# A change to a kernel

A Trainium2 kernel in raw Bass for eight cores. Each change is traced through the code before it is run; then its result is given, and at the end why.

## The inputs

The reference program's inputs, by name, type and shape, before any split over the cores:

~~~text
L0_attn_hidden_states: float32 [2, 4096, 2048]
L0_attn_Wq: float32 [2048, 2048]
L0_attn_Wk: float32 [2048, 512]
L0_attn_Wv: float32 [2048, 512]
L0_attn_Wo: float32 [2048, 2048]
L0_ffn_gate_w: int32 [8192, 2048]
L0_ffn_gate_scale: float32 [8192]
L0_ffn_up_w: int32 [8192, 2048]
L0_ffn_up_scale: float32 [8192]
L0_ffn_down_w: int32 [2048, 8192]
L0_ffn_down_scale: float32 [2048]
~~~

## The kernel

This version passes the check below. Parts that the changes do not touch are left out, as marked.

~~~python
import contextlib
import numpy as np
import ml_dtypes
import concourse.bass as bass
import concourse.mybir as mybir
from concourse.bass_utils import run_bass_kernel_spmd
F32 = mybir.dt.float32
BF16 = mybir.dt.bfloat16
F16 = mybir.dt.float16
I32 = mybir.dt.int32
U16 = mybir.dt.uint16
AF = mybir.ActivationFunctionType
ALU = mybir.AluOpType
AX = mybir.AxisListType
B, S, D = 2, 4096, 2048
HQ, HKV, HD = 16, 4, 128
NCORES = 8
T = 1024
HALO = 512
TK = T + HALO
KC = D // 128
IC = 8192 // 128
NQT = T // 128
EPS = 1e-5
BIG = 1.0e30
HALF = 32
NP = IC // 2
HP = NP // 2
FIN = 12
NIT = HQ * NQT
NPR = 8
LAG = 13
PLAG = 11
NQU = 28
SB0 = 16512
KB = 1024
def build_nc():
    nc = bass.Bass("TRN2", target_bir_lowering=False)
    x_own = nc.dram_tensor("x_own", [KC, 128, T], F32, kind="ExternalInput")
    x_halo = nc.dram_tensor("x_halo", [128, KC * HALO], F32, kind="ExternalInput")
    x_res = nc.dram_tensor("x_res", [NQT, 128, D], F32, kind="ExternalInput")
    masks = nc.dram_tensor("masks", [128, 512], BF16, kind="ExternalInput")
    later = nc.dram_tensor("later", [128, 128], U16, kind="ExternalInput")
    parts = nc.dram_tensor("parts", [128, 1024], BF16, kind="ExternalInput")
    wq_os = nc.dram_tensor("wq_os", [HQ, 128, 2048], F32, kind="ExternalInput")
    wk_os = nc.dram_tensor("wk_os", [HKV, 128, 2048], F32, kind="ExternalInput")
    wv_ks = nc.dram_tensor("wv_ks", [KC, 128, 512], F32, kind="ExternalInput")
    wo_bs = nc.dram_tensor("wo_bs", [4, 128, HQ * 512], F32, kind="ExternalInput")
    wg_is = nc.dram_tensor("wg_is", [IC, 128, 2048], I32, kind="ExternalInput")
    wu_is = nc.dram_tensor("wu_is", [IC, 128, 2048], I32, kind="ExternalInput")
    wd_bs = nc.dram_tensor("wd_bs", [4, 16, 128, 2048], I32, kind="ExternalInput")
    gu_scl = nc.dram_tensor("gu_scl", [128, 128], F32, kind="ExternalInput")
    d_scl = nc.dram_tensor("d_scl", [128, D], F32, kind="ExternalInput")
    ident = nc.dram_tensor("ident", [128, 128], BF16, kind="ExternalInput")
    y1s = nc.dram_tensor("y1s", [NQT, 128, D], F32)
    y_out = nc.dram_tensor("y", [NQT, 128, D], F32, kind="ExternalOutput")
    def at(name, cols, dt, off):
        return nc.alloc_sbuf_tensor_at(name, [128, cols], dt, offset=SB0 + off)
# ... lines 59 to 80 left out
    yA, yC = at("yA", KC * 512, F16, 80 * KB), at("yC", KC * 512, F16, 96 * KB)
    yT3, yT2, yT4 = [at(n, 8 * 512, F16, o * KB) for n, o in (("yT3", 32), ("yT2", 48), ("yT4", 40))]
    y1b = [at(f"y1b{i}", D, F16, (112, 116, 40, 44)[i % 4] * KB) for i in range(8)]
    raw_off = [136, 140, 144, 148, 160, 164, 112, 116]
    raw = [at(f"raw{i}", 2048, F16, raw_off[i] * KB) for i in range(8)]
    cmb_off = [152, 154, 168, 170, 156, 158] + [172 + 2 * i for i in range(6)]
    cmb = [at(f"cmb{i}", 1024, F16, cmb_off[i] * KB) for i in range(12)]
    ra, rb, rc, rd = [[at(f"{n}_{m}", 512, F32, (o + 2 * m) * KB) for m in range(2)]
# ... lines 89 to 114 left out
    def hcols(c, a, n):
        return ht[c // 4][:, T * (c % 4) + a:T * (c % 4) + a + n]
    with contextlib.ExitStack() as ctx:
        ps = [ctx.enter_context(nc.psum_tensor(f"ps{i}", [128, 1024], F32)) for i in range(4)]
        def bank(b):
            return ps[b // 2][:, 512 * (b % 2):512 * (b % 2) + 512]
        def sem(name):
            return ctx.enter_context(nc.semaphore(name))
# ... lines 123 to 131 left out
        ld_gu = [sem(f"ld_gu{i}") for i in range(8)]
# ... lines 133 to 140 left out
        pe_wo, pe_m, pe_wd, pe_dt, pe_f = (sem("pe_wo"), sem("pe_m"), sem("pe_wd"), sem("pe_dt"), sem("pe_f"))
# ... lines 142 to 145 left out
        ve_wo, ve_bn, ve_ag, ve_eps, ve_rs, ve_nm, ve_y7 = (sem("ve_wo"), sem("ve_bn"), sem("ve_ag"), sem("ve_eps"),
                                                            sem("ve_rs"), sem("ve_nm"), sem("ve_y7"))
        ve_t3, ve_t2, ve_t4, ve_t1, ve_cw, ve_s = (sem("ve_t3"), sem("ve_t2"), sem("ve_t4"), sem("ve_t1"),
                                                   sem("ve_cw"), sem("ve_s"))
        ve_b, ve_u2, ve_u3, ve_c21, ve_u4, ve_c22, ve_c12 = (sem("ve_b"), sem("ve_u2"), sem("ve_u3"), sem("ve_c21"),
                                                             sem("ve_u4"), sem("ve_c22"), sem("ve_c12"))
        ve_h, ve_cd, ve_dx, ve_da, ve_cf = sem("ve_h"), sem("ve_cd"), sem("ve_dx"), sem("ve_da"), sem("ve_cf")
        ac_p, ac_exp, ac_q, ac_sd, ac_y1, ac_cw, ac_a, ac_sil, ac_yn = (
            sem("ac_p"), sem("ac_exp"), sem("ac_q"), sem("ac_sd"), sem("ac_y1"), sem("ac_cw"), sem("ac_a"),
            sem("ac_sil"), sem("ac_yn"))
# ... lines 156 to 159 left out
        def qunit(u):
            if u < 4:
                return u, 1
            return 4 + (u - 4) // 8 * 4 + u % 4, (u - 4) // 4 % 2
        Q2, Q3, Q1, Q4 = 0, 2, 4, 6
        def rslot(p, m, r):
            return 4 * (p % 2) + 2 * r + m
        def cslot(p, q, m):
            return (8 * p + q + m) % 12
        def cfree(e, p, k):
            c = 8 * p + k
            if c >= 12:
                q, kk = (c - 12) // 8, (c - 12) % 8
                e.wait_ge(pe_m, 14 * q + (4, 5, 6, 7, 10, 11, 12, 13)[kk] + 1)
            elif k in (2, 3) or c >= 6:
                e.wait_ge(pe_wo, 32)
        def wpos(b, j):
            if (b, j) == (0, 7):
                return 9
            if b == 1 and j < 2:
                return 7 + j
            return 8 * b + j
# ... lines 182 to 184 left out
        WA = 32
        NW = len(slabs)
        @block.tensor
        def _(t):
            def free(b, r):
                if r == 2 or r == 3:
                    t.wait_ge(ve_p, 8 * (r - 1) + b + 1)
                elif b % 2 == 0:
                    t.wait_ge(ve_p, (0, 4, 0, 0, 24)[r] + b // 2 + 1)
                else:
                    t.wait_ge(ac_p, (0, 4, 0, 0, 8)[r] + b // 2 + 1)
            for q in range(2):
                for k in range(8 * q, 8 * q + 8):
                    t.wait_ge(ld_xv[k], 32)
                    for j in range(8):
# ... lines 200 to 203 left out
                        if k == 8 * q + 7:
                            mm.then_inc(pe_p, 1)
                for g in range(HKV):
                    t.wait_ge(ld_wk[q][min(g, 2)], 16 if g < 2 else 32)
# ... lines 208 to 236 left out
            def values(m):
                g, qt = m // 8, m % 8
                t.wait_ge(ve_part, 2 * m + 2)
                if m >= 1:
                    t.wait_ge(ac_pv, m)
                for b in range(5):
                    vo = 512 * (qt + b) + 128 * g
                    mm = t.matmul(bank(6), vT[:, vo:vo + 128],
                                  pT[m % 3][:, 512 * b:512 * b + 512], start=(b == 0), stop=(b == 4))
                mm.then_inc(pe_pv, 1)
            def wo_tile(b, j):
                if j == 0 or (b, j) == (1, 2):
                    t.wait_ge(ld_wo[b % 2], (64, 128, 128)[b - 1])
                if b > 1:
                    t.wait_ge(ve_wo, wpos(b - 1, j) + 1)
                elif j < 4 or j == 7:
                    t.wait_ge(ac_exp, NIT)
                elif j < 6:
                    t.wait_ge(ve_wo, wpos(0, j + 2) + 1)
                else:
                    t.wait_ge(ac_pv, NIT // 4)
                for h in range(HQ):
                    mm = t.matmul(bank(j), attn[:, T * h + 128 * j:T * h + 128 * j + 128],
                                  wo[b % 2][:, 512 * h:512 * h + 512], start=(h == 0), stop=(h == HQ - 1))
                mm.then_inc(pe_wo, 1)
            t.wait_ge(ld_msk, 64)
            for n in range(NIT + 16):
                if n < NIT:
# ... lines 265 to 284 left out
                    if qt < 4:
                        mm = t.matmul(far, idn[:, :], msk[:, 0:128], start=False, stop=True)
                    mm.then_inc(pe_sc, 1)
                if n == NIT + 12:
                    wo_tile(1, 0)
                    wo_tile(1, 1)
                    values(NIT // 4 - 1)
                if n < 4 * NQU:
# ... lines 293 to 302 left out
                    if n % 4 == 3:
                        mm.then_inc(pe_q, 1)
                else:
                    j, part = (n - 4 * NQU) // 4, n % 4
                    if part == 0:
# ... lines 308 to 310 left out
                        else:
                            t.wait_ge(ve_wo, j - 1)
                    if part == 3:
                        t.wait_ge(ac_pv, 25 + j)
                    for h in range(4 * part, 4 * part + 4):
                        mm = t.matmul(bank(4 + j % 2), attn[:, T * h + 128 * j:T * h + 128 * j + 128],
                                      wo[0][:, 512 * h:512 * h + 512], start=(h == 0), stop=(h == HQ - 1))
                    if part == 3:
                        mm.then_inc(pe_wo, 1)
                if n >= LAG and n % 4 == LAG % 4 and n - LAG < NIT - 4:
                    values((n - LAG) // 4)
            for b in range(1, 4):
                for j in range(2 if b == 1 else 0, NQT):
                    wo_tile(b, j)
            def empty(p, x):
                if p % HP == 0 and x < 8:
                    if p == 0:
                        t.wait_ge(ve_wo, 24 + x + 1)
                    else:
                        t.wait_ge(ve_dx, 24 + x + 1)
                    return
                q, y = (14 * p + x - 8) // 14, (14 * p + x - 8) % 14
                reader = (ac_a, ve_b, ve_u2, ve_u3, ve_c21, ve_c22, ve_c12)[y // 2]
                t.wait_ge(reader, 2 * q + y % 2 + 1)
            def product(p, x, w, y):
                for k in range(8):
                    mm = t.matmul(bank((14 * p + x) % 8), w[:, 128 * k:128 * k + 128],
                                  y[:, 512 * k:512 * k + 512], start=(k == 0), stop=(k == 7))
                mm.then_inc(pe_m, 1)
            def pair(p):
                for m in range(2):
                    t.wait_ge(ac_cw, 2 * p + m + 1)
                    empty(p, m)
                    if p == 0 and m == 0:
                        for j in range(4):
                            t.wait_ge(ld_tr[j], 16)
                    product(p, m, raw[rslot(p, m, 0)][:, 0:1024], yA[:, 0:4096])
                for m in range(2):
                    empty(p, 2 + m)
                    product(p, 2 + m, raw[rslot(p, m, 0)][:, 1024:2048], yA[:, 4096:8192])
                for m in range(2):
                    t.wait_ge(ve_s, 8 * p + 2 + m + 1)
                    empty(p, 4 + m)
                    if p == 0 and m == 0:
                        t.wait_ge(ve_t2, 4)
                    product(p, 4 + m, cmb[cslot(p, Q2, m)], yT2)
                for m in range(2):
                    t.wait_ge(ve_s, 8 * p + 4 + m + 1)
                    empty(p, 6 + m)
                    if p == 0 and m == 0:
                        t.wait_ge(ve_t3, 4)
                    product(p, 6 + m, cmb[cslot(p, Q3, m)], yT3)
                for m in range(2):
                    t.wait_ge(ve_cw, 2 * p + m + 1)
                    empty(p, 8 + m)
                    if p == 0 and m == 0:
                        t.wait_ge(ve_t4, 1)
                    product(p, 8 + m, raw[rslot(p, m, 1)][:, 1024:2048], yT4)
                for m in range(2):
                    t.wait_ge(ve_s, 8 * p + m + 1)
                    empty(p, 10 + m)
                    if p == 0 and m == 0:
                        t.wait_ge(ve_t1, 1)
                    product(p, 10 + m, cmb[cslot(p, Q1, m)], yC[:, 0:4096])
                for m in range(2):
                    t.wait_ge(ve_s, 8 * p + 6 + m + 1)
                    empty(p, 12 + m)
                    if p == 0 and m == 0:
                        for j in range(4, NQT):
                            t.wait_ge(ld_tr[j], 16 if j < NQT - 1 else 32)
                    product(p, 12 + m, cmb[cslot(p, Q4, m)], yC[:, 4096:8192])
            def down(lo, hi, q):
                for d in range(lo, hi):
                    _, b, ss = stages[d]
                    for n, s in enumerate(ss):
                        w = first_slab[d] + n
                        t.wait_ge(ve_cd, w + 1)
                        if d == lo:
                            t.wait_ge(ve_h, 4 * (q - HP) + 4 + 8 * (s - 8 * lo // 4) + 8)
                        for j in range(8):
                            if n == 0:
                                if d > lo:
                                    t.wait_ge(ve_dx, 8 * (d - 1) + j + 1)
                                elif j < 2:
                                    t.wait_ge(ve_u3, 2 * q + j + 1)
                                elif j < 4:
                                    t.wait_ge(ve_c21, 2 * q + j - 1)
                                elif j < 6:
                                    t.wait_ge(ve_c22, 2 * q + j - 3)
                                else:
                                    t.wait_ge(ve_c12, 2 * q + j - 5)
                            for c in range(4):
                                mm = t.matmul(bank(j), hcols((4 * s + c) % HALF, 128 * j, 128),
                                              wd[w % 4][:, 512 * c:512 * c + 512],
                                              start=(n == 0 and c == 0), stop=(n == len(ss) - 1 and c == 3))
                            if n == len(ss) - 1:
                                mm.then_inc(pe_dt, 1)
                            if n < len(ss) - 1 and j == 7:
                                mm.then_inc(pe_wd, 1)
            for p in range(HP):
                pair(p)
            down(0, 4, HP - 1)
            for p in range(HP, NP):
                pair(p)
            down(4, 8, NP - 1)
            for j in range(NQT):
                for b in range(4):
                    for s in range(3):
                        if j == 0:
                            t.wait_ge(ve_cf, 3 * b + s + 1)
                        if s == 0:
                            if j < 2:
                                t.wait_ge(ve_dx, 56 + 4 * j + b + 1)
                            else:
                                t.wait_ge(ve_fx, 4 * (j - 2) + b + 1)
# ... lines 426 to 431 left out
                    if (j, b) == (NQT - 1, 3):
                        t.wait_ge(ve_fx, 25)
                        for q in range(2):
                            for c in range(FIN):
                                w = wdf[9 + c // 4][:, 512 * (c % 4) + 256 * q:512 * (c % 4) + 256 * q + 256]
                                mm = t.matmul(bank(7 - 7 * q)[:, 0:256],
                                              hcols(20 + c, 128 * j, 128), w, start=(c == 0), stop=(c == FIN - 1))
                            mm.then_inc(pe_f, 1)
                    else:
                        mm.then_inc(pe_f, 1)
        def slab_read(e, w):
            d, _, _ = slabs[w]
            if w == first_slab[d] + len(stages[d][2]) - 1:
                e.wait_ge(pe_dt, 8 * d + 8)
            else:
                e.wait_ge(pe_wd, w + 1 - d)
        @block.vector
        def _(v):
            def cen2(p, m):
                r = rslot(p, m, 1)
                v.wait_ge(ld_gu[r], 16 * (p // 2 + 1))
                v.tensor_scalar(raw[r][:, :], raw[r][:, :], -128.0, None, ALU.add).then_inc(ve_cw, 1)
            def quarter(p, m, i, k):
                return raw[rslot(p, m, i - 1)][:, 1024 * (k - 1):1024 * k]
            def sum1(p, m):
                v.wait_ge(ve_cw, 2 * p + m + 1)
                cfree(v, p, Q1 + m)
                if p > 0:
                    v.wait_ge(ve_s, 8 * p)
                v.tensor_tensor(cmb[cslot(p, Q1, m)][:, :], quarter(p, m, 2, 1), quarter(p, m, 2, 2),
                                ALU.add).then_inc(ve_s, 1)
            def sum2(p, m):
                v.wait_ge(ac_cw, 2 * p + m + 1)
                v.wait_ge(ve_s, 8 * p + m + 1)
                cfree(v, p, Q2 + m)
                v.tensor_tensor(cmb[cslot(p, Q2, m)][:, :], cmb[cslot(p, Q1, m)][:, :], quarter(p, m, 1, 1),
                                ALU.subtract).then_inc(ve_s, 1)
            def sum3(p, m):
                cfree(v, p, Q3 + m)
                v.tensor_tensor(cmb[cslot(p, Q3, m)][:, :], quarter(p, m, 1, 1), quarter(p, m, 2, 1),
                                ALU.subtract).then_inc(ve_s, 1)
            def sum4(p, m):
                v.wait_ge(ve_s, 8 * p + 2 + m + 1)
                cfree(v, p, Q4 + m)
                v.tensor_tensor(cmb[cslot(p, Q4, m)][:, :], quarter(p, m, 1, 2), cmb[cslot(p, Q2, m)][:, :],
                                ALU.subtract).then_inc(ve_s, 1)
            def cen_wd(w):
                v.wait_ge(ld_wd[w % 4], 16 * (w // 4 + 1))
                v.tensor_scalar(wd[w % 4][:, :], wd[w % 4][:, :], -128.0, None, ALU.add).then_inc(ve_cd, 1)
            def cen_wf(n):
                v.wait_ge(ld_wf[n // 6], 96)
                v.tensor_scalar(wdf[n][:, :], wdf[n][:, :], -128.0, None, ALU.add).then_inc(ve_cf, 1)
            for j in range(0, 8, 2):
                v.wait_ge(pe_p, j + 1)
# ... lines 486 to 515 left out
            def add_wo(b, j):
                if b == 0:
                    v.wait_ge(ld_xr0[j], 16)
                else:
                    v.wait_ge(ld_xr[b - 1][j // 4], 64)
                v.wait_ge(pe_wo, wpos(b, j) + 1)
                sl = Sx[j][:, 512 * b:512 * b + 512]
                v.tensor_tensor(sl, sl, bank(j if b > 0 else 4 + j % 2), ALU.add).then_inc(ve_wo, 1)
            def far_keys(m):
                for r in range(4):
                    v.wait_ge(ld_pt[4 * (m % 2) + r], 16 * (m // 2 + 1))
                if m >= 3:
                    v.wait_ge(pe_pv, m - 2)
                v.tensor_tensor(pT[m % 3][:, 0:512], pT[m % 3][:, 2048:2560], prt[:, 512:1024],
                                ALU.mult).then_inc(ve_part, 1)
            def own_keys(m):
                v.wait_ge(ve_part, 2 * m + 1)
                v.tensor_tensor(pT[m % 3][:, 2048:2560], pT[m % 3][:, 2048:2560], prt[:, 0:512],
                                ALU.mult).then_inc(ve_part, 1)
# ... lines 535 to 572 left out
            for n in range(NQT):
                v.wait_ge(ld_xr[2][n // 4], 64)
                v.wait_ge(pe_wo, 24 + n + 1)
                sl = Sx[n][:, 1536:2048]
                v.tensor_tensor(sl, sl, bank(n), ALU.add).then_inc(ve_wo, 1)
                v.wait_ge(ve_wo, 24 + n + 1)
                v.bn_stats(bst[n][:, 18:24], sl).then_inc(ve_bn, 1)
                v.wait_ge(ve_bn, 24 + n + 1)
# ... lines 581 to 588 left out
            v.tensor_scalar(y1b[NQT - 1][:, 1024:2048], Sx[NQT - 1][:, 1024:2048], rs1[NQT - 1][:, :], nm1[NQT - 1][:, :],
                            ALU.mult, ALU.add).then_inc(ve_y7, 1)
            def tok(buf, j):
                return buf.rearrange("p (k q) -> p k q", k=8)[:, :, 128 * j:128 * j + 128]
            yB11, yB21 = yA[:, 0:4096], yA[:, 4096:8192]
            yB12, yB22 = yC[:, 0:4096], yC[:, 4096:8192]
            def t3_t2(j):
                v.wait_ge(ld_tr[4 + j], 16 if j < 3 else 32)
                v.tensor_tensor(tok(yT3[:, :], j), tok(yB22, j), tok(yB12, j), ALU.subtract).then_inc(ve_t3, 1)
                v.wait_ge(ve_t3, j + 1)
                if j == 0:
                    for i in range(4):
                        v.wait_ge(ld_tr[i], 16)
                v.tensor_tensor(tok(yT2[:, :], j), tok(yT3[:, :], j), tok(yB11, j), ALU.add).then_inc(ve_t2, 1)
            def c11(p, m):
                v.wait_ge(pe_m, 14 * p + 2 + m + 1)
                v.wait_ge(ac_a, 2 * p + m + 1)
                if p > 0:
                    if m == 0:
                        v.wait_ge(ac_sil, 4 * p - 3)
                    else:
                        v.wait_ge(ve_h, 4 * p - 3)
                if p == HP:
                    v.wait_ge(st_yb[0], 256)
                v.tensor_tensor(rb[m][:, :], ra[m][:, :], bank((14 * p + 2 + m) % 8), ALU.add).then_inc(ve_b, 1)
            def u2(p, m):
                v.wait_ge(pe_m, 14 * p + 4 + m + 1)
                v.wait_ge(ve_b, 2 * p + m + 1)
                v.tensor_tensor(ra[m][:, :], ra[m][:, :], bank((14 * p + 4 + m) % 8), ALU.add).then_inc(ve_u2, 1)
            def u3(p, m):
                v.wait_ge(pe_m, 14 * p + 6 + m + 1)
                v.wait_ge(ve_u2, 2 * p + m + 1)
                if p > 0:
                    if m == 0:
                        v.wait_ge(ac_sil, 4 * p - 1)
                    else:
                        v.wait_ge(ve_h, 4 * p - 1)
                if p == HP:
                    v.wait_ge(st_yb[1], 256)
                v.tensor_tensor(rc[m][:, :], ra[m][:, :], bank((14 * p + 6 + m) % 8), ALU.add).then_inc(ve_u3, 1)
            def c21(p, m):
                v.wait_ge(pe_m, 14 * p + 8 + m + 1)
                v.wait_ge(ve_u3, 2 * p + m + 1)
                if p > 0:
                    if m == 0:
                        v.wait_ge(ac_sil, 4 * p - 2)
                    else:
                        v.wait_ge(ve_h, 4 * p - 2)
                v.tensor_tensor(rd[m][:, :], rc[m][:, :], bank((14 * p + 8 + m) % 8),
                                ALU.subtract).then_inc(ve_c21, 1)
            def u4_c22(p, m):
                v.wait_ge(pe_m, 14 * p + 10 + m + 1)
                v.wait_ge(ve_u3, 2 * p + m + 1)
                v.tensor_tensor(ra[m][:, :], ra[m][:, :], bank((14 * p + 10 + m) % 8), ALU.add).then_inc(ve_u4, 1)
                v.wait_ge(ve_c21, 2 * p + m + 1)
                v.tensor_tensor(rc[m][:, :], rc[m][:, :], bank((14 * p + 10 + m) % 8), ALU.add).then_inc(ve_c22, 1)
            def c12(p, m):
                v.wait_ge(pe_m, 14 * p + 12 + m + 1)
                v.wait_ge(ve_u4, 2 * p + m + 1)
                v.tensor_tensor(ra[m][:, :], ra[m][:, :], bank((14 * p + 12 + m) % 8), ALU.add).then_inc(ve_c12, 1)
            def hprod(p, x):
                i, tt = ((2 * p, 0), (2 * p + 1, 0), (2 * p + 1, 1), (2 * p, 1))[x]
                v.wait_ge(ac_sil, 4 * p + x + 1)
                if x == 0:
                    v.wait_ge(ve_b, 2 * p + 2)
                elif x == 1:
                    v.wait_ge(ve_c21, 2 * p + 2)
                elif x == 2:
                    v.wait_ge(ve_c22, 2 * p + 2)
                else:
                    v.wait_ge(ve_c12, 2 * p + 2)
                src = (rb, rd, rc, ra)[x][1][:, :]
                if x == 0 and p in (0, 2, 4):
                    v.wait_ge(st_sp[p // 4], (64, 80, 96)[p // 2])
                v.scalar_tensor_tensor(hcols(i % HALF, 512 * tt, 512), src, gus[:, 64 + i:65 + i],
                                       sil[x % 2][:, :], ALU.mult, ALU.mult).then_inc(ve_h, 1)
# ... lines 665 to 704 left out
            def first_pair():
# ... lines 706 to 715 left out
                c11(0, 1)
                v.wait_ge(ve_t3, 4)
                v.tensor_tensor(yB12, yB12, yB11, ALU.subtract).then_inc(ve_t1, 1)
                sum4(0, 0)
                sum4(0, 1)
                v.wait_ge(ld_scl, 16)
                hprod(0, 0)
                for m in range(2):
                    u2(0, m)
                for m in range(2):
                    u3(0, m)
                for m in range(2):
# ... lines 728 to 745 left out
            def evac(d, j, b):
                v.wait_ge(pe_dt, 8 * d + j + 1)
                if 8 * d + j >= 2:
                    v.wait_ge(ve_da, 8 * d + j - 1)
                v.tensor_tensor(tmp[j % 2][:, :], bank(j), dsc[:, 512 * b:512 * b + 512],
                                ALU.mult).then_inc(ve_dx, 1)
            def accum(d, j, b):
                v.wait_ge(ve_dx, 8 * d + j + 1)
                if d < 4:
                    v.wait_ge(ac_yn, 8 * d + j + 1)
                    sl = ybk[j][:, :]
                else:
                    v.wait_ge(ld_sy[b], 128)
                    sl = Sy[j][:, 512 * b:512 * b + 512]
                v.tensor_tensor(sl, sl, tmp[j % 2][:, :], ALU.add).then_inc(ve_da, 1)
            def down(lo, hi):
                end = first_slab[hi - 1] + len(stages[hi - 1][2])
                nxt = first_slab[lo] + 2
                for d in range(lo, hi):
                    _, b, ss = stages[d]
                    last = first_slab[d] + len(ss) - 1
                    while nxt <= min(last + 1, end - 1):
                        cen_wd(nxt)
                        nxt += 1
                    if d == lo:
                        v.wait_ge(ve_h, 4 * HP if lo == 0 else 4 * NP)
                        v.wait_ge(ld_dsc, 16)
                    evac(d, 0, b)
                    for j in range(1, 8):
                        evac(d, j, b)
                        accum(d, j - 1, b)
                        if j == 4 and nxt < end:
                            cen_wd(nxt)
                            nxt += 1
                    accum(d, 7, b)
                    if d in (4, 6):
                        for n in range(3 * d - 12, 3 * d - 6):
                            cen_wf(n)
# ... lines 784 to 790 left out
            NF = 4 * NQT
            def stats(n):
                j, b = n // 4, n % 4
                v.wait_ge(po_fa, n + 1)
                dst = bsl if j == NQT - 1 else bst[j]
                v.bn_stats(dst[:, 6 * b:6 * b + 6], Sy[j][:, 512 * b:512 * b + 512]).then_inc(ve_fb, 1)
            def norm(j):
                v.wait_ge(ve_fb, 4 * j + 4 if j < NQT - 1 else 4 * j + 5)
                v.bn_aggr(mv[j][:, :], bst[j][:, :] if j < NQT - 1 else bsl[:, :]).then_inc(ve_fg, 1)
                v.wait_ge(ac_fs, j + 1)
                v.reciprocal(rs[j][:, :], sd[j][:, :]).then_inc(ve_fr, 1)
                v.wait_ge(ve_fr, j + 1)
                v.scalar_tensor_tensor(nm[j][:, :], mv[j][:, 0:1], -1.0, rs[j][:, :], ALU.mult,
                                       ALU.mult).then_inc(ve_fn, 1)
# ... lines 805 to 837 left out
        def _(s):
# ... lines 839 to 844 left out
            for j in (1, 3):
                s.wait_ge(pe_p, 32 + j + 1)
                s.copy(vT[:, 512 * j:512 * j + 512], bank(j)).then_inc(ac_p, 1)
            for g in (1, 3):
                s.wait_ge(pe_p, 36 + g + 1)
                s.copy(kT[:, TK * g:TK * g + HALO], bank(4 + g)).then_inc(ac_p, 1)
            for hh in (1, 3):
                s.wait_ge(pe_p, 40 + hh + 1)
                s.activation(qT[0][:, T * hh:T * hh + 512], bank(hh), AF.Copy, bias=0.0,
                             scale=-1.0 / HD).then_inc(ac_p, 1)
            def attn_out(m):
                g, qt = m // 8, m % 8
                s.wait_ge(pe_pv, m + 1)
                out = attn[:, T * 4 * g:T * 4 * g + 4 * T].rearrange("p (h q) -> p h q", h=4)
                s.copy(out[:, :, 128 * qt:128 * qt + 128],
                       bank(6).rearrange("p (h q) -> p h q", h=4)).then_inc(ac_pv, 1)
# ... lines 861 to 877 left out
            def spill(j):
                s.dma_start(y1s[j, :, :], Sx[j][:, :]).then_inc(st_sp[min(j // 2, 1)], 16)
            def cen1(p, m):
                r = rslot(p, m, 0)
                s.wait_ge(ld_gu[r], 16 * (p // 2 + 1))
                s.activation(raw[r][:, :], raw[r][:, :], AF.Copy, bias=-128.0, scale=1.0).then_inc(ac_cw, 1)
            def spill_block(j, b):
                s.dma_start(y1s[j, :, 512 * b:512 * b + 512], Sx[j][:, 512 * b:512 * b + 512]).then_inc(st_sp[0], 16)
            for b in range(3):
                s.wait_ge(ve_wo, wpos(b, 0) + 1)
                spill_block(0, b)
            cen1(0, 0)
            cen1(0, 1)
            s.wait_ge(ve_eps, 1)
            for n in range(NQT):
                s.wait_ge(ve_ag, n + 1)
                s.activation(sd[n][:, :], mv[n][:, 1:2], AF.Sqrt, bias=eps[:, :]).then_inc(ac_sd, 1)
# ... lines 895 to 901 left out
                             scale=rs1[n][:, :]).then_inc(ac_y1, 1)
            s.wait_ge(ld_scl, 16)
            def copy_a(p, m):
                s.wait_ge(pe_m, 14 * p + m + 1)
                if p > 0:
                    if m == 0:
                        s.wait_ge(ac_sil, 4 * p)
                    else:
                        s.wait_ge(ve_h, 4 * p)
                if p == HP:
                    s.wait_ge(st_yb[0], 256)
                s.copy(ra[m][:, :], bank((14 * p + m) % 8)).then_inc(ac_a, 1)
            def sil_of(p, x):
                i = 2 * p + (0, 1, 1, 0)[x]
                s.wait_ge((ve_b, ve_c21, ve_c22, ve_c12)[x], 2 * p + 1)
                src = (rb, rd, rc, ra)[x][0][:, :]
                if 4 * p + x >= 2:
                    s.wait_ge(ve_h, 4 * p + x - 1)
                if p == HP and x == 0:
                    s.wait_ge(ve_da, 32)
                s.activation(sil[x % 2][:, :], src, AF.Silu, bias=0.0, scale=gus[:, i:i + 1]).then_inc(ac_sil, 1)
            def spair(p):
                copy_a(p, 0)
# ... lines 925 to 934 left out
                    spill(2 * p)
                    spill(2 * p + 1)
                sil_of(p, 1)
                if p == 0:
                    cen1(1, 0)
                    cen1(1, 1)
                sil_of(p, 2)
                sil_of(p, 3)
            for p in range(HP):
# ... lines 944 to 962 left out
        def _(g):
# ... lines 964 to 979 left out
            def xr(b, j):
                g.dma_start(Sx[j][:, 512 * b:512 * b + 512],
                            x_res[j, :, 512 * b:512 * b + 512]).then_inc(ld_xr0[j] if b == 0 else ld_xr[b - 1][j // 4], 16)
# ... lines 983 to 1006 left out
                    xr(b, j)
            def gu(p, x):
                src = wg_is if x % 2 == 0 else wu_is
                r = 4 * (p % 2) + x
                g.dma_start(raw[r][:, :], src[2 * p + x // 2, :, :]).then_inc(ld_gu[r], 16)
            g.wait_ge(pe_pv, 32)
            for i in range(8):
                g.wait_ge(ld_pt[i], 256)
            for b in range(2, 4):
# ... lines 1016 to 1019 left out
                if b == 3:
                    gu(0, 2)
                    gu(0, 3)
                if b == 2:
                    gu(0, 0)
                    gu(0, 1)
            g.wait_ge(pe_wo, 32)
            for j in range(NQT):
                g.wait_ge(ld_tr[j], 16 if j < NQT - 1 else 32)
            for x in range(4):
                gu(1, x)
            def first_free(p):
                g.wait_ge(pe_m, 14 * p + 4)
                g.wait_ge(ve_s, 8 * p + 8)
            def second_free(p):
                g.wait_ge(pe_m, 14 * p + 10)
            def wds(w):
                if w >= 4:
                    slab_read(g, w - 4)
                _, b, sl = slabs[w]
                g.dma_start(wd[w % 4][:, :], wd_bs[b, sl, :, :]).then_inc(ld_wd[w % 4], 16)
# ... lines 1041 to 1063 left out
            def wfs(n):
                g.dma_start(wdf[n][:, :], wd_bs[n // 3, 13 + n % 3, :, :]).then_inc(ld_wf[n // 6], 16)
# ... lines 1066 to 1084 left out
            for n in range(4 * NQT - 1):
                j, b = n // 4, n % 4
                sl = Sy[j][:, 512 * b:512 * b + 512]
                g.wait_ge(ve_fx, n + 1)
                g.tensor_tensor(sl, sl, tmf[n % 4][:, :], ALU.add).then_inc(po_fa, 1)
        @block.sync
        def _(sy):
            sy.wait_ge(ld_xv[KC - 1], 32)
            sy.dma_start(msk[:, :], masks[:, :]).then_inc(ld_msk, 16)
            sy.dma_start(idn[:, :], ident[:, :]).then_inc(ld_msk, 16)
            sy.dma_start(ltr[:, :], later[:, :]).then_inc(ld_msk, 16)
            sy.dma_start(prt[:, :], parts[:, :]).then_inc(ld_msk, 16)
            for n in range(NIT):
                m = n // 4
                sy.wait_ge(po_nm, n + 1)
                if m >= 3:
                    sy.wait_ge(pe_pv, m - 2)
                out = pT[m % 3][:, :].rearrange("p (b h q) -> p b h q", b=5, h=4)
                sy.dma_start_transpose(out[:, 1:5, n % 4, :], prb[n % NPR][:, :]).then_inc(ld_pt[n % 8], 16)
            sy.wait_ge(pe_pv, 32)
            for i in range(8):
                sy.wait_ge(ld_pt[i], 256)
            sy.dma_start(gus[:, :], gu_scl[:, :]).then_inc(ld_scl, 16)
            for j in range(NQT - 1):
                dst = (yA if j < 4 else yC)[:, :].rearrange("p (k q) -> p k q", k=KC)
                sy.wait_ge(ac_y1, j + 1)
                sy.dma_start_transpose(dst[:, :, 128 * (j % 4):128 * (j % 4) + 128], y1b[j][:, :]).then_inc(ld_tr[j], 16)
            dst = yC[:, :].rearrange("p (k q) -> p k q", k=KC)
            sy.wait_ge(ve_y7, 1)
            sy.dma_start_transpose(dst[:, 8:16, 384:512], y1b[NQT - 1][:, 1024:2048]).then_inc(ld_tr[NQT - 1], 16)
            sy.wait_ge(ac_y1, NQT)
            sy.dma_start_transpose(dst[:, 0:8, 384:512], y1b[NQT - 1][:, 0:1024]).then_inc(ld_tr[NQT - 1], 16)
            sy.dma_start(dsc[:, :], d_scl[:, :]).then_inc(ld_dsc, 16)
            for j in range(2):
                sy.wait_ge(st_sp[j], (80, 96)[j])
            sy.wait_ge(pe_m, 14 * HP)
            sy.wait_ge(ac_sil, 4 * HP)
            sy.wait_ge(ve_h, 4 * HP)
            for d in range(4):
                for j in range(NQT):
                    if d > 0:
                        sy.wait_ge(st_yb[j // 4], 64 * d)
                    sy.dma_start(ybk[j][:, :], y1s[j, :, 512 * d:512 * d + 512]).then_inc(ld_yb, 16)
                for j in range(NQT):
                    sy.wait_ge(ve_da, 8 * d + j + 1)
                    sy.dma_start(y1s[j, :, 512 * d:512 * d + 512], ybk[j][:, :]).then_inc(st_yb[j // 4], 16)
            for j in range(2):
                sy.wait_ge(st_yb[j], 256)
            sy.wait_ge(pe_m, 14 * NP)
            sy.wait_ge(ac_sil, 4 * NP)
            sy.wait_ge(ve_h, 4 * NP)
            for b in range(4):
                for j in range(NQT):
                    sy.dma_start(Sy[j][:, 512 * b:512 * b + 512],
                                 y1s[j, :, 512 * b:512 * b + 512]).then_inc(ld_sy[b], 16)
            for j in range(NQT - 1):
                for q in range(2):
                    sy.wait_ge(ac_y2, 2 * j + q + 1)
                    sy.dma_start(y_out[j, :, 1024 * q:1024 * q + 1024],
                                 Sy[j][:, 1024 * q:1024 * q + 1024]).then_inc(st_y, 16)
            for q in range(3):
                sy.wait_ge(ve_y2, q + 1)
                sy.dma_start(y_out[NQT - 1, :, 512 * q:512 * q + 512],
                             Sy[NQT - 1][:, 512 * q:512 * q + 512]).then_inc(st_y, 16)
            sy.wait_ge(st_y, 16 * (2 * NQT + 2))
    return nc
def _prep_shared(inp):
# ... lines 1152 to 1161 left out
    def oslab(W, oc):
        return np.ascontiguousarray(W.reshape(KC, 128, oc, 128).transpose(2, 1, 0, 3).reshape(oc, 128, KC * 128))
    def islab(W):
        return np.ascontiguousarray(W.reshape(IC, 128, KC, 128).transpose(0, 3, 2, 1).reshape(IC, 128, KC * 128))
# ... lines 1166 to 1172 left out
    parts = np.tile(np.stack([later.T == 0, later.T == 1])[:, :, None, :], (1, 1, 4, 1))
# ... lines 1174 to 1177 left out
def _mk_masks(part):
    return np.full((128, 512), BIG if part == 0 else 0.0, np.float32).astype(ml_dtypes.bfloat16)
def _prep_core(x, c):
    b, part = c // 4, c % 4
    tok0 = T * part
    xb = np.asarray(x)[b]
    x_res = np.ascontiguousarray(xb[tok0:tok0 + T].reshape(NQT, 128, D))
    x_own = np.ascontiguousarray(xb[tok0:tok0 + T].T.reshape(KC, 128, T))
    halo = np.zeros((HALO, D), np.float32)
    if part:
        halo[:] = xb[tok0 - HALO:tok0]
    x_halo = np.ascontiguousarray(halo.T.reshape(KC, 128, HALO).transpose(1, 0, 2).reshape(128, KC * HALO))
    return dict(x_own=x_own, x_res=x_res, x_halo=x_halo, masks=_mk_masks(part))
# ... lines 1191 to 1206 left out
~~~

## The check

Each version is built for the chip and then run in the instruction-level simulator with its race detector on. The run must end, and the outputs must be finite and agree with the reference within bounds. A version can fail by a data race, a semaphore race, a deadlock, NaN or inf, wrong values, a read of memory that it has not written, or a refusal by the build. The simulator fills memory that was never written with NaN and refuses most reads of bytes that still belong to an earlier tile.

## Change 1, to the kernel above

~~~diff
--- before.py
+++ after.py
@@ -81,8 +81,8 @@
     yA, yC = at("yA", KC * 512, F16, 80 * KB), at("yC", KC * 512, F16, 96 * KB)
     yT3, yT2, yT4 = [at(n, 8 * 512, F16, o * KB) for n, o in (("yT3", 32), ("yT2", 48), ("yT4", 40))]
     y1b = [at(f"y1b{i}", D, F16, (112, 116, 40, 44)[i % 4] * KB) for i in range(8)]
-    raw_off = [136, 140, 144, 148, 160, 164, 112, 116]
-    raw = [at(f"raw{i}", 2048, F16, raw_off[i] * KB) for i in range(8)]
+    raw_off = [136, 140, 144, 148, 160, 164, 112, 116, 192.5, 196.5]
+    raw = [at(f"raw{i}", 2048, F16, int(raw_off[i] * KB)) for i in range(10)]
     cmb_off = [152, 154, 168, 170, 156, 158] + [172 + 2 * i for i in range(6)]
     cmb = [at(f"cmb{i}", 1024, F16, cmb_off[i] * KB) for i in range(12)]
     ra, rb, rc, rd = [[at(f"{n}_{m}", 512, F32, (o + 2 * m) * KB) for m in range(2)]
@@ -163,14 +163,28 @@
             return 4 + (u - 4) // 8 * 4 + u % 4, (u - 4) // 4 % 2
         Q2, Q3, Q1, Q4 = 0, 2, 4, 6
         def rslot(p, m, r):
+            if p == 1 and r == 0:
+                return 8 + m
             return 4 * (p % 2) + 2 * r + m
+        def mcount(p, x):
+            if p == 0 and x >= 4:
+                return x + 5
+            if p == 1 and x < 4:
+                return x + 5
+            return 14 * p + x + 1
+        def mbank(p, x):
+            if p == 0 and x >= 4:
+                return bank(x % 4)
+            if p == 1 and x < 4:
+                return bank(4 + x)
+            return bank((14 * p + x) % 8)
         def cslot(p, q, m):
             return (8 * p + q + m) % 12
         def cfree(e, p, k):
             c = 8 * p + k
             if c >= 12:
                 q, kk = (c - 12) // 8, (c - 12) % 8
-                e.wait_ge(pe_m, 14 * q + (4, 5, 6, 7, 10, 11, 12, 13)[kk] + 1)
+                e.wait_ge(pe_m, mcount(q, (4, 5, 6, 7, 10, 11, 12, 13)[kk]))
             elif k in (2, 3) or c >= 6:
                 e.wait_ge(pe_wo, 32)
         def wpos(b, j):
@@ -285,6 +299,8 @@
                     if qt < 4:
                         mm = t.matmul(far, idn[:, :], msk[:, 0:128], start=False, stop=True)
                     mm.then_inc(pe_sc, 1)
+                if n >= LAG and n % 4 == LAG % 4 and n - LAG < NIT - 4:
+                    values((n - LAG) // 4)
                 if n == NIT + 12:
                     wo_tile(1, 0)
                     wo_tile(1, 1)
@@ -317,27 +333,28 @@
                                       wo[0][:, 512 * h:512 * h + 512], start=(h == 0), stop=(h == HQ - 1))
                     if part == 3:
                         mm.then_inc(pe_wo, 1)
-                if n >= LAG and n % 4 == LAG % 4 and n - LAG < NIT - 4:
-                    values((n - LAG) // 4)
             for b in range(1, 4):
                 for j in range(2 if b == 1 else 0, NQT):
                     wo_tile(b, j)
             def empty(p, x):
-                if p % HP == 0 and x < 8:
-                    if p == 0:
-                        t.wait_ge(ve_wo, 24 + x + 1)
-                    else:
-                        t.wait_ge(ve_dx, 24 + x + 1)
+                if p == 0 and x < 4 or p == 1 and x < 4:
+                    t.wait_ge(ve_wo, 24 + 4 * p + x + 1)
+                    return
+                if p == 0:
+                    t.wait_ge((ac_a, ve_b, ve_u2, ve_u3, ve_c21)[x // 2 - 2], x % 2 + 1)
+                    return
+                if p == 1 and 6 <= x < 10:
+                    t.wait_ge((ac_a, ve_b)[x // 2 - 3], 2 + x % 2 + 1)
                     return
                 q, y = (14 * p + x - 8) // 14, (14 * p + x - 8) % 14
                 reader = (ac_a, ve_b, ve_u2, ve_u3, ve_c21, ve_c22, ve_c12)[y // 2]
                 t.wait_ge(reader, 2 * q + y % 2 + 1)
             def product(p, x, w, y):
                 for k in range(8):
-                    mm = t.matmul(bank((14 * p + x) % 8), w[:, 128 * k:128 * k + 128],
+                    mm = t.matmul(mbank(p, x), w[:, 128 * k:128 * k + 128],
                                   y[:, 512 * k:512 * k + 512], start=(k == 0), stop=(k == 7))
                 mm.then_inc(pe_m, 1)
-            def pair(p):
+            def pair_own(p):
                 for m in range(2):
                     t.wait_ge(ac_cw, 2 * p + m + 1)
                     empty(p, m)
@@ -348,6 +365,7 @@
                 for m in range(2):
                     empty(p, 2 + m)
                     product(p, 2 + m, raw[rslot(p, m, 0)][:, 1024:2048], yA[:, 4096:8192])
+            def pair_rest(p):
                 for m in range(2):
                     t.wait_ge(ve_s, 8 * p + 2 + m + 1)
                     empty(p, 4 + m)
@@ -407,11 +425,17 @@
                                 mm.then_inc(pe_dt, 1)
                             if n < len(ss) - 1 and j == 7:
                                 mm.then_inc(pe_wd, 1)
-            for p in range(HP):
-                pair(p)
+            pair_own(0)
+            pair_own(1)
+            pair_rest(0)
+            pair_rest(1)
+            for p in range(2, HP):
+                pair_own(p)
+                pair_rest(p)
             down(0, 4, HP - 1)
             for p in range(HP, NP):
-                pair(p)
+                pair_own(p)
+                pair_rest(p)
             down(4, 8, NP - 1)
             for j in range(NQT):
                 for b in range(4):
@@ -449,7 +473,7 @@
         def _(v):
             def cen2(p, m):
                 r = rslot(p, m, 1)
-                v.wait_ge(ld_gu[r], 16 * (p // 2 + 1))
+                v.wait_ge(ld_gu[r % 8 + r // 8 * 4], 16 * (p // 2 + 1))
                 v.tensor_scalar(raw[r][:, :], raw[r][:, :], -128.0, None, ALU.add).then_inc(ve_cw, 1)
             def quarter(p, m, i, k):
                 return raw[rslot(p, m, i - 1)][:, 1024 * (k - 1):1024 * k]
@@ -601,7 +625,7 @@
                         v.wait_ge(ld_tr[i], 16)
                 v.tensor_tensor(tok(yT2[:, :], j), tok(yT3[:, :], j), tok(yB11, j), ALU.add).then_inc(ve_t2, 1)
             def c11(p, m):
-                v.wait_ge(pe_m, 14 * p + 2 + m + 1)
+                v.wait_ge(pe_m, mcount(p, 2 + m))
                 v.wait_ge(ac_a, 2 * p + m + 1)
                 if p > 0:
                     if m == 0:
@@ -610,13 +634,13 @@
                         v.wait_ge(ve_h, 4 * p - 3)
                 if p == HP:
                     v.wait_ge(st_yb[0], 256)
-                v.tensor_tensor(rb[m][:, :], ra[m][:, :], bank((14 * p + 2 + m) % 8), ALU.add).then_inc(ve_b, 1)
+                v.tensor_tensor(rb[m][:, :], ra[m][:, :], mbank(p, 2 + m), ALU.add).then_inc(ve_b, 1)
             def u2(p, m):
-                v.wait_ge(pe_m, 14 * p + 4 + m + 1)
+                v.wait_ge(pe_m, mcount(p, 4 + m))
                 v.wait_ge(ve_b, 2 * p + m + 1)
-                v.tensor_tensor(ra[m][:, :], ra[m][:, :], bank((14 * p + 4 + m) % 8), ALU.add).then_inc(ve_u2, 1)
+                v.tensor_tensor(ra[m][:, :], ra[m][:, :], mbank(p, 4 + m), ALU.add).then_inc(ve_u2, 1)
             def u3(p, m):
-                v.wait_ge(pe_m, 14 * p + 6 + m + 1)
+                v.wait_ge(pe_m, mcount(p, 6 + m))
                 v.wait_ge(ve_u2, 2 * p + m + 1)
                 if p > 0:
                     if m == 0:
@@ -625,27 +649,27 @@
                         v.wait_ge(ve_h, 4 * p - 1)
                 if p == HP:
                     v.wait_ge(st_yb[1], 256)
-                v.tensor_tensor(rc[m][:, :], ra[m][:, :], bank((14 * p + 6 + m) % 8), ALU.add).then_inc(ve_u3, 1)
+                v.tensor_tensor(rc[m][:, :], ra[m][:, :], mbank(p, 6 + m), ALU.add).then_inc(ve_u3, 1)
             def c21(p, m):
-                v.wait_ge(pe_m, 14 * p + 8 + m + 1)
+                v.wait_ge(pe_m, mcount(p, 8 + m))
                 v.wait_ge(ve_u3, 2 * p + m + 1)
                 if p > 0:
                     if m == 0:
                         v.wait_ge(ac_sil, 4 * p - 2)
                     else:
                         v.wait_ge(ve_h, 4 * p - 2)
-                v.tensor_tensor(rd[m][:, :], rc[m][:, :], bank((14 * p + 8 + m) % 8),
+                v.tensor_tensor(rd[m][:, :], rc[m][:, :], mbank(p, 8 + m),
                                 ALU.subtract).then_inc(ve_c21, 1)
             def u4_c22(p, m):
-                v.wait_ge(pe_m, 14 * p + 10 + m + 1)
+                v.wait_ge(pe_m, mcount(p, 10 + m))
                 v.wait_ge(ve_u3, 2 * p + m + 1)
-                v.tensor_tensor(ra[m][:, :], ra[m][:, :], bank((14 * p + 10 + m) % 8), ALU.add).then_inc(ve_u4, 1)
+                v.tensor_tensor(ra[m][:, :], ra[m][:, :], mbank(p, 10 + m), ALU.add).then_inc(ve_u4, 1)
                 v.wait_ge(ve_c21, 2 * p + m + 1)
-                v.tensor_tensor(rc[m][:, :], rc[m][:, :], bank((14 * p + 10 + m) % 8), ALU.add).then_inc(ve_c22, 1)
+                v.tensor_tensor(rc[m][:, :], rc[m][:, :], mbank(p, 10 + m), ALU.add).then_inc(ve_c22, 1)
             def c12(p, m):
-                v.wait_ge(pe_m, 14 * p + 12 + m + 1)
+                v.wait_ge(pe_m, mcount(p, 12 + m))
                 v.wait_ge(ve_u4, 2 * p + m + 1)
-                v.tensor_tensor(ra[m][:, :], ra[m][:, :], bank((14 * p + 12 + m) % 8), ALU.add).then_inc(ve_c12, 1)
+                v.tensor_tensor(ra[m][:, :], ra[m][:, :], mbank(p, 12 + m), ALU.add).then_inc(ve_c12, 1)
             def hprod(p, x):
                 i, tt = ((2 * p, 0), (2 * p + 1, 0), (2 * p + 1, 1), (2 * p, 1))[x]
                 v.wait_ge(ac_sil, 4 * p + x + 1)
@@ -716,12 +740,12 @@
                 c11(0, 1)
                 v.wait_ge(ve_t3, 4)
                 v.tensor_tensor(yB12, yB12, yB11, ALU.subtract).then_inc(ve_t1, 1)
+                for m in range(2):
+                    u2(0, m)
                 sum4(0, 0)
                 sum4(0, 1)
                 v.wait_ge(ld_scl, 16)
                 hprod(0, 0)
-                for m in range(2):
-                    u2(0, m)
                 for m in range(2):
                     u3(0, m)
                 for m in range(2):
@@ -879,7 +903,7 @@
                 s.dma_start(y1s[j, :, :], Sx[j][:, :]).then_inc(st_sp[min(j // 2, 1)], 16)
             def cen1(p, m):
                 r = rslot(p, m, 0)
-                s.wait_ge(ld_gu[r], 16 * (p // 2 + 1))
+                s.wait_ge(ld_gu[r % 8 + r // 8 * 4], 16 * (p // 2 + 1))
                 s.activation(raw[r][:, :], raw[r][:, :], AF.Copy, bias=-128.0, scale=1.0).then_inc(ac_cw, 1)
             def spill_block(j, b):
                 s.dma_start(y1s[j, :, 512 * b:512 * b + 512], Sx[j][:, 512 * b:512 * b + 512]).then_inc(st_sp[0], 16)
@@ -888,6 +912,8 @@
                 spill_block(0, b)
             cen1(0, 0)
             cen1(0, 1)
+            cen1(1, 0)
+            cen1(1, 1)
             s.wait_ge(ve_eps, 1)
             for n in range(NQT):
                 s.wait_ge(ve_ag, n + 1)
@@ -902,7 +928,7 @@
                              scale=rs1[n][:, :]).then_inc(ac_y1, 1)
             s.wait_ge(ld_scl, 16)
             def copy_a(p, m):
-                s.wait_ge(pe_m, 14 * p + m + 1)
+                s.wait_ge(pe_m, mcount(p, m))
                 if p > 0:
                     if m == 0:
                         s.wait_ge(ac_sil, 4 * p)
@@ -910,7 +936,7 @@
                         s.wait_ge(ve_h, 4 * p)
                 if p == HP:
                     s.wait_ge(st_yb[0], 256)
-                s.copy(ra[m][:, :], bank((14 * p + m) % 8)).then_inc(ac_a, 1)
+                s.copy(ra[m][:, :], mbank(p, m)).then_inc(ac_a, 1)
             def sil_of(p, x):
                 i = 2 * p + (0, 1, 1, 0)[x]
                 s.wait_ge((ve_b, ve_c21, ve_c22, ve_c12)[x], 2 * p + 1)
@@ -935,9 +961,6 @@
                     spill(2 * p)
                     spill(2 * p + 1)
                 sil_of(p, 1)
-                if p == 0:
-                    cen1(1, 0)
-                    cen1(1, 1)
                 sil_of(p, 2)
                 sil_of(p, 3)
             for p in range(HP):
@@ -1007,8 +1030,8 @@
                     xr(b, j)
             def gu(p, x):
                 src = wg_is if x % 2 == 0 else wu_is
-                r = 4 * (p % 2) + x
-                g.dma_start(raw[r][:, :], src[2 * p + x // 2, :, :]).then_inc(ld_gu[r], 16)
+                r = rslot(p, x % 2, x // 2)
+                g.dma_start(raw[r][:, :], src[2 * p + x // 2, :, :]).then_inc(ld_gu[r % 8 + r // 8 * 4], 16)
             g.wait_ge(pe_pv, 32)
             for i in range(8):
                 g.wait_ge(ld_pt[i], 256)
@@ -1020,19 +1043,21 @@
                 if b == 3:
                     gu(0, 2)
                     gu(0, 3)
+                    gu(1, 0)
+                    gu(1, 1)
                 if b == 2:
                     gu(0, 0)
                     gu(0, 1)
             g.wait_ge(pe_wo, 32)
             for j in range(NQT):
                 g.wait_ge(ld_tr[j], 16 if j < NQT - 1 else 32)
-            for x in range(4):
+            for x in range(2, 4):
                 gu(1, x)
             def first_free(p):
-                g.wait_ge(pe_m, 14 * p + 4)
+                g.wait_ge(pe_m, mcount(p, 3))
                 g.wait_ge(ve_s, 8 * p + 8)
             def second_free(p):
-                g.wait_ge(pe_m, 14 * p + 10)
+                g.wait_ge(pe_m, mcount(p, 9))
             def wds(w):
                 if w >= 4:
                     slab_read(g, w - 4)
@@ -1114,6 +1139,8 @@
             sy.dma_start_transpose(dst[:, 8:16, 384:512], y1b[NQT - 1][:, 1024:2048]).then_inc(ld_tr[NQT - 1], 16)
             sy.wait_ge(ac_y1, NQT)
             sy.dma_start_transpose(dst[:, 0:8, 384:512], y1b[NQT - 1][:, 0:1024]).then_inc(ld_tr[NQT - 1], 16)
+            sy.wait_ge(pe_m, mcount(1, 3))
+            sy.wait_ge(ve_s, 16)
             sy.dma_start(dsc[:, :], d_scl[:, :]).then_inc(ld_dsc, 16)
             for j in range(2):
                 sy.wait_ge(st_sp[j], (80, 96)[j])
~~~

### Trace

1. The diff, hunk by hunk.
- `raw_off`, `raw`: ten slots; raw8 and raw9 at 192.5 and 196.5 KB.
- `rslot`: pair 1 with r=0 maps to 8+m. New `mcount` and `mbank`; `cfree` counts through `mcount`.
- Tensor loop: `values` moves ahead of the Wo and Q work of the same iteration.
- `empty` rewritten; `product` uses `mbank`; `pair` is split into `pair_own` and `pair_rest`; order own(0), own(1), rest(0), rest(1), then as before.
- `cen2`, `cen1`, `gu`: `ld_gu` index becomes `r % 8 + r // 8 * 4`.
- `c11` to `c12`, `copy_a`: `mcount` and `mbank`.
- `first_pair`: `u2` moves ahead of `sum4`.
- Scalar: `cen1(1, m)` moves ahead of the `ve_eps` wait and leaves `spair`.
- GpSimd: `gu(1,0)` and `gu(1,1)` move into the b==3 step; `first_free` and `second_free` use `mcount`.
- Sync: two waits ahead of the `dsc` load.

2. Space and overlap of raw8 and raw9. A slot is 2048 × 2 = 4096 B, so raw9 ends at SB0 + 200.5 KB = 16512 + 205312 = 221824 B, under 229376. The pair covers exactly 8 KB, the size of a 2048-column F32 `dsc`, and the new waits before that load suggest sharing. `dsc`'s address and any earlier owner of those bytes are left out. If shared, the last readers of raw8/9 are products (1,0..3), `sum2`, `sum3` and `sum4` of pair 1; `pe_m >= mcount(1,3)` = 8 and `ve_s >= 16` cover all of them.

3. `ld_gu` counts. r=8 gives index 4, r=9 index 5. Pair 1 waits 16 there; pair 3, back in raw4/5, waits 16·(3//2+1) = 32 on the same semaphores. `gu`'s `rslot(p, x % 2, x // 2)` equals the old 4·(p%2)+x outside pair 1, so loads and readers agree.

4. `mcount` against the issue order. own(0) makes 1..4; own(1) makes 5..8 (x+5); rest(0), x=4..13, makes 9..18 (x+5); rest(1) makes 19..28 = 14+x+1. Pair 2 starts at 29 = 28+0+1. Every value matches. `cfree` for c=12 waits mcount(0,4)=9, the product that reads cmb slot 0.

5. `empty`, first trips, with `mbank`.
- (0,0..3): banks 0..3, `ve_wo` 25..28. (1,0..3): banks 4..7, `ve_wo` 29..32. Both follow the `ve_wo` add that reads that bank.
- (0,4),(0,5) reuse banks 0,1 after `copy_a`: `ac_a` 1,2. (0,6),(0,7) use banks 2,3 after `c11`: `ve_b`. (0,8) bank 0 after u2; (0,10) bank 2 after u3; (0,12) bank 0 after c21. The index `x // 2 - 2` picks those in turn.
- (1,4): bank 2, formula q=0, y=10, `ve_c22 >= 1`; the prior holder is (0,10), whose last reader is c22. Matches.
- (1,6..9): banks 4..7, prior (1,0..3): `ac_a` 3,4 and `ve_b` 3,4. Matches.

6. (1,10) goes to bank 24%8 = 0, last held by (0,12), whose reader is `c12(0,0)`. The formula gives 16: q=1, y=2, `ve_b >= 3`. Is `c12` ordered by that? `c11(1,0)` waits `ac_a >= 3`; `copy_a(1,0)` waits `ac_sil >= 4`; `sil_of(0,3)` waits `ve_c12 >= 1`. For (1,11): `ve_b >= 4`, then `ac_a >= 4`, `ve_h >= 4`, and `hprod(0,3)` waits `ve_c12 >= 2`. Closed by that chain. (1,12): bank 2, y=4, `ve_u2 >= 3`, prior (1,4), its reader. Pair 2, x=0: bank 4, 20 gives y=6, `ve_u3 >= 3`, prior (1,6). Regular from there.

7. `empty` at the half, p = HP. IC=64, NP=32, HP=16. The old text tested `p % HP == 0 and x < 8` and for p=16 ran `t.wait_ge(ve_dx, 24 + x + 1)`. The new text has no branch for p=16. It falls to the formula: 14·16+0−8 = 216, q=15, y=6, reader `ve_u3`, wait 31. That is a reader of pair 15, which `down(0, 4, HP - 1)` had already waited for before it overwrote all eight banks.

8. Does another line order product (16,0) after `evac(3, 0, b)`? Bank (224+0)%8 = 0. In `down(0,4)` stage 3 the tensor queue writes `bank(j)` and increments `pe_dt` to 25..32; its only `ve_dx` wait there is `8 * (d - 1) + j + 1`, at most 24. `evac(3,0)` waits `pe_dt >= 25`, reads `bank(0)` on VectorE and makes `ve_dx` 25. Next on the tensor queue is `pair_own(16)`: `ac_cw >= 33`, `empty` with `ve_u3 >= 31`, then a matmul with start=True into bank 0.

9. Could `ac_cw >= 33` carry the order? `cen1(16,0)` printed waits only on `ld_gu[0]` at 144. Its place on the scalar queue and the `gu(16,·)` issue point are left out. It must come before `copy_a(16,0)`, which needs product (16,0). Even if it follows the scalar's 32 `ac_yn` operations, those can follow stage 3's `ybk` loads, which wait `st_yb` at 192, and so only `ve_da` of stage 2. `sil_of`'s `ve_da >= 32` and `copy_a`'s `st_yb` wait come after the product. Products (16,1..3) have the same gap on banks 1..3 (u3, then `ve_c21`, of pair 15); from x=4 a `ve_s` wait may help. So no printed line orders the VectorE read of bank 0 before the TensorE write. The Trainium skill's PSUM page says TensorE writing a bank and quadrant that VectorE reads needs a semaphore, since hardware neither arbitrates nor stalls.

10. Can an earlier deadlock come first? `values` moves inside iterations with n%4 == 1; `pe_q` rises at n%4 == 3 and Wo's `pe_wo` at part 3, so it passes no printed increment that a waiter needs. `cen1(1,·)` on the scalar queue needs `gu(1,0)`, which follows Wo progress driven by `ve_wo`, not by the later scalar work; the b==3 waits are partly left out. `u2(0,m)` needs `pe_m` 9,10, whose products need `ve_s` 3,4, `ve_t2` and `ac_a`, not `sum4`. The `dsc` load waits for pair 1's sums, and only `down` needs `ld_dsc`. No cycle appears.

11. Slot reuse. `first_free(0)` waits 4 and `ve_s` 8, `second_free(0)` waits 14 = (0,9). Pair 3 loads raw4/5, which pair 1 no longer uses.

12. Weighing. The reordered start of pairs 0 and 1 is consistent. The dropped `ve_dx` case at p=16 leaves stage 3's evacuation and the first products of the second half unordered on banks 0..3, whatever the timing. A race report is the forecast; wrong values would come only on an unlucky overlap. The residual doubt is the hidden placement of `cen1(16)` and `gu(16)`.

Verdict before the run: it fails with a data race (chance of passing: 7 in 100).

### Result

The version failed with a data race.

~~~text
PsumBankConflict: PSUM bank conflict (core 0): PE WRITE(ps0) and the earlier DVE READ(ps0) both use PSUM bank 0, partitions 0-31, and nothing orders them: the earlier instruction is DVE instruction #1117 and engine PE is only synchronized with DVE instructions through #1116.
Prior Instruction I-12378 : DVE TensorTensor out=[dt.float32@tmp0_278_set:[[512, 128], [1, 512]]] in=[dt.float32@ps0_set:[[1024, 128], [1, 512]], dt.float32@dsc_188_set+1536:[[2048, 128], [1, 512]]] op=AluOpType.mult  update:S[ve_dx]++1
Current Instruction I-6057 :  PE Matmult out=[dt.float32@ps0_set:[[1024, 128], [1, 512]]] in=[dt.float16@yA_104_set:[[8192, 128], [1, 512]], dt.float16@raw0_117_set:[[2048, 128], [1, 128]]] start_tensor_calc=True stop_tensor_calc=False tile_size=(128, 128) tile_position=(0, 0) 
~~~

## Trying a fix

Steps 7 to 9 found this fault: `tmp0` and `dsc` at +1536 fit `evac(3, 0, b)` reading bank 0 (`ps0`), and `raw0` with `yA` fits product (16,0). A repair can give `empty` back its `ve_dx` wait for pair 16, x below 8.

~~~diff
--- before.py
+++ after.py
@@ -343,4 +343,7 @@
                 if p == 0:
                     t.wait_ge((ac_a, ve_b, ve_u2, ve_u3, ve_c21)[x // 2 - 2], x % 2 + 1)
+                    return
+                if p == HP and x < 8:
+                    t.wait_ge(ve_dx, 24 + x + 1)
                     return
                 if p == 1 and 6 <= x < 10:
~~~

Product (16,x) uses bank x for x below 8, and `ve_dx` at 25+x is reached by `evac(3, x, b)`, the last read of that bank, so all eight are ordered. The evacuations need only stage 3 and earlier work, as in the passing kernel, so no cycle is added. Pairs 0 and 1 keep their own branches. A second fault hidden in the later part remains possible, but the remaining counts agree with the issue order. Chance of passing: 92 in 100.

The patched version passed the check.

The passing run confirms that the `ve_dx` wait closes the race and that no second fault shows in the check; the patched version was not run on a chip. The patch cures the fault: each wait names the last VectorE read of the bank, as the first kernel did. It gives up no part of the change, only the unordered overlap of stage 3's evacuation with the first products of pair 16. The report names bank 0 alone. Whether products (16,4..7) needed the restored wait rests on the left-out places of the sums on the VectorE queue, since each of those products already waits on `ve_s`.

## Why change 1 failed

Before the change, `if p % HP == 0 and x < 8` sent p = 16 to `t.wait_ge(ve_dx, 24 + x + 1)`, which held each of the first eight products of the second half until the evacuation of its bank. The rewritten `empty` has no case for p = 16, so in `empty` product (16,0) waited only for `ve_u3` at 31, a count reached before `down(0, 4, HP - 1)` wrote bank 0.

The rule, from the checker's message and the Trainium skill's PSUM page: accesses by two engines to one bank and quadrant must be ordered by semaphores, directly or through a chain of waits. A run on a chip can go wrong too: that page says that colliding readers mostly get wrong data.

The trace in hindsight. The forecast was right. Steps 7 and 8 decided it, and both hold. Step 9 leaned on the left-out places of `cen1(16, 0)` and `gu(16, ...)`; the report settles that they give no order. Step 2's sharing of `dsc` with the new slots stays unprinted; the message confirms only that `dsc` has 2048 columns. Step 6's chain through `ac_sil` and `ve_h` recounts correctly, and the patched version keeps it and passes without a direct `ve_c12` wait.

To carry over. When a function that guards PSUM bank reuse is rewritten for a new start-up order, run every special case of the old one through the new one, here p = 16 after `down`, and check that the fallback wait orders the last reader of the bank, either by naming it or through a chain such as the one in step 6, and not only an older reader.
